# A change to a kernel

A Trainium2 kernel in Tile. Each change is traced through the code before it is run; then its result is given, and at the end why.

## The inputs

From the reference program:

~~~python
kernel_name = 'mk_recurrent_d1_jaxref_r8_4b7ec9'
def setup_inputs(seed: int=0):
    np.random.seed(seed)
    _w = jnp.asarray
    def _L0_attn_setup():
        import jax, jax.numpy as jnp
        import numpy as np
        import math
        B, L, D, H = (32, 64, 512, 32)
        HD = D // H
        key = jax.random.key(seed)
        ks = jax.random.split(key, 9)
        s = 1.0 / math.sqrt(D)
        return {'x': jax.random.normal(ks[0], (B, L, D), jnp.float32), 'Wq': jax.random.normal(ks[1], (D, D), jnp.float32) * s, 'bq': jax.random.normal(ks[2], (D,), jnp.float32) * s, 'Wk': jax.random.normal(ks[3], (D, D), jnp.float32) * s, 'bk': jax.random.normal(ks[4], (D,), jnp.float32) * s, 'Wv': jax.random.normal(ks[5], (D, D), jnp.float32) * s, 'bv': jax.random.normal(ks[6], (D,), jnp.float32) * s, 'Wo': jax.random.normal(ks[7], (D, D), jnp.float32) * s, 'bo': jax.random.normal(ks[8], (D,), jnp.float32) * s}
    _L0_attn_in = _L0_attn_setup()
    def _L0_ffn_setup():
        import jax, jax.numpy as jnp
        import numpy as np
        BATCH, TOK, DIM, OUT = (4, 256, 512, 512)
        E, R, TOP_K = (8, 16, 2)
        SCALING = 16.0 / R
        key = jax.random.key(seed)
        ks = jax.random.split(key, 6)
        return {'x': jax.random.normal(ks[0], (BATCH, TOK, DIM), dtype=jnp.float32), 'W_base': jax.random.normal(ks[1], (OUT, DIM), dtype=jnp.float32) / np.sqrt(DIM), 'b_base': jax.random.normal(ks[2], (OUT,), dtype=jnp.float32) * 0.01, 'W_gate': jax.random.normal(ks[3], (E, DIM), dtype=jnp.float32) * 0.01, 'A': jax.random.normal(ks[4], (E, R, DIM), dtype=jnp.float32) / np.sqrt(DIM), 'B': jax.random.normal(ks[5], (OUT, OUT // OUT * R * 0 + R), dtype=jnp.float32)[None].repeat(E, 0) * 0.0 + jax.random.normal(ks[5], (E, OUT, R), dtype=jnp.float32) * 0.02}
    _L0_ffn_in = _L0_ffn_setup()
    _d = {'L0_attn_x': _L0_attn_in['x'], 'L0_attn_Wq': _L0_attn_in['Wq'], 'L0_attn_bq': _L0_attn_in['bq'], 'L0_attn_Wk': _L0_attn_in['Wk'], 'L0_attn_bk': _L0_attn_in['bk'], 'L0_attn_Wv': _L0_attn_in['Wv'], 'L0_attn_bv': _L0_attn_in['bv'], 'L0_attn_Wo': _L0_attn_in['Wo'], 'L0_attn_bo': _L0_attn_in['bo'], 'L0_ffn_W_base': _L0_ffn_in['W_base'], 'L0_ffn_b_base': _L0_ffn_in['b_base'], 'L0_ffn_W_gate': _L0_ffn_in['W_gate'], 'L0_ffn_A': _L0_ffn_in['A'], 'L0_ffn_B': _L0_ffn_in['B']}
    _x0 = _d['L0_attn_x']
    _d['L0_attn_x'] = jax.random.normal(jax.random.fold_in(jax.random.key(seed), 1), (2, 1024, 512), dtype=_x0.dtype)
    del _x0
    return _d
~~~

## The kernel

This version passes the check below. Parts that the changes do not touch are left out, as marked.

~~~python
from contextlib import ExitStack
import concourse.bass as bass
import concourse.tile as tile
from concourse import mybir
# ... lines 5 to 10 stand in the diff
ALU = mybir.AluOpType
AX = mybir.AxisListType
PSUM = bass.MemoryType.PSUM
ENGINES = {getattr(mybir.EngineType, e) for e in ("PE", "DVE", "Activation", "Pool", "SP")}
P = 128
D = 512
H = 32
HD = 16
HP = 32
VS = HD + 1
VW = H * VS + HP - VS
NG = H // 4
KC = D // P
E = 8
R = 16
ER = E * R
# ... lines 27 to 30 left out
Z_LOW, Z_HIGH = 1.0e-20, 1.0e20
# ... lines 32 to 57 left out
def direct(ctx, tc, sound, x, wq, wk, wv, wo, wb, wa, wg, wB, bq, bk, bv, bo, bb, out):
    nc = tc.nc
    ve = Metered(nc.vector)
    NB, L, _ = x.shape
    C = 512
    NC = L // C
    TT = C // P
    ctx.enter_context(tc.manual_schedule(engines=ENGINES))
    cst = ctx.enter_context(tc.tile_pool(name="cst", bufs=1))
    sb = ctx.enter_context(tc.tile_pool(name="sb", bufs=2))
    small = ctx.enter_context(tc.tile_pool(name="small", bufs=3))
    ps_s = ctx.enter_context(tc.tile_pool(name="ps_s", bufs=2, space=PSUM))
    dram = ctx.enter_context(tc.tile_pool(name="dram", bufs=2, space=bass.MemoryType.DRAM))
    ps_mm = ctx.enter_context(tc.tile_pool(name="ps_mm", bufs=2, space=PSUM))
    ps_av = ctx.enter_context(tc.tile_pool(name="ps_av", bufs=2, space=PSUM))
    def chunk_tile(b, c):
        return sb.tile([P, TT, D], F32, tag="x", bufs=1, name=f"x_{b}_{c}")
# ... lines 75 to 77 left out
        nc.sync.dma_start(out=first[t], in_=x[0, t * P : (t + 1) * P, :])
    def load_qk(oc):
# ... lines 80 to 89 stand in the diff
        return t
    def load_b(src, name):
# ... lines 92 to 98 stand in the diff
    wv_sb = load_whole(wv, "wv")
    bv_sb = load_b(bv, "bv_sb")
    wqks.append(load_qk(1))
    wag_sb = cst.tile([P, KC, ER + E], F32, name="wag_sb")
    wB_sb = cst.tile([P, D], F32, name="wB_sb")
    bb_sb = cst.tile([P, D], F32, name="bb_sb")
# ... lines 105 to 116 left out
    ident = cst.tile([P, P], F32, name="ident")
    make_identity(nc, ident)
    warm = ps_mm.tile([P, D], F32, tag="mm", name="warm")
    for n in range(4 * WARM):
        nc.tensor.matmul(
            warm[:, n % 4 * P : n % 4 * P + P], lhsT=ident, rhs=ident, start=True, stop=True
# ... lines 123 to 130 stand in the diff
    for par in range(2):
        ve.tensor_reduce(
            half[:, par : par + 1],
            ident.rearrange("p (s a d) -> p a s d", a=2, d=HD)[:, par],
# ... lines 135 to 148 left out
    ones = cst.tile([P, 1], F32, name="ones")
    nc.gpsimd.memset(ones, 1.0)
    W = C // HD
    dens = cst.tile([P, NB * KC * NC - 1, W], F32, name="dens")
    rc_last = cst.tile([P, 2, TT, 4], F32, name="rc_last")
    MM = 0.853
# ... lines 155 to 161 stand in the diff
        for j in range(0, P, 32):
            nc.tensor.matmul(
                o[j : j + 32],
                lhsT=lhsT[:, j : j + 32] if len(lhsT.shape) == 2 else lhsT[:, j // 32],
                rhs=rhs,
                start=start,
                stop=stop,
            )
    def statistics(xs):
        nt = len(xs)
        mv = small.tile([P, TT, 2], F32, tag="mv", name="mv")
# ... lines 173 to 179 stand in the diff
        ve.tensor_scalar(rstd[:, 0:nt], mv[:, 0:nt, 1], LN_EPS, None, ALU.add)
        nc.gpsimd.tensor_tensor(
            rstd[:, 0:nt], rstd[:, 0:nt], mhalf.to_broadcast([P, nt]), ALU.pow
# ... lines 183 to 189 left out
    SQ = 32
    NS = P // SQ
    def layernorm_task(b, c):
# ... lines 193 to 201 left out
        tiles = [xt[:, t] for t in range(TT)]
        for _ in range(3 if b else 2):
# ... lines 204 to 210 left out
        xnT = sb.tile([P, KC, C], F32, tag="xnT", bufs=3, name=f"xnT_{b}_{c}")
        for k0 in range(0, KC, 2):
# ... lines 213 to 226 left out
            def place(k0=k0, scr=scr):
                for q in range(NS):
                    nc.sync.dma_start(
                        out=xnT[q * SQ : (q + 1) * SQ, k0 : k0 + 2].rearrange(
                            "d k (i m) -> d k i m", i=NS
                        ),
                        in_=scr[:, :, :, q].rearrange("i d k m -> d k i m"),
                    )
            later.append((now[0] + 1, place))
            for _ in range(0 if k0 else 1 + b):
                yield WAIT
        xnTs[b, c] = xnT
# ... lines 239 to 247 stand in the diff
            pt = mm_tile("pt_x")
            for k in range(KC):
                nc.tensor.transpose(
                    pt[:, k * P : (k + 1) * P], first[t][:, k * P : (k + 1) * P], ident
                )
            nc.scalar.copy(
# ... lines 254 to 256 left out
        def project_first(ps, w, t):
            cols = slice(t * P, (t + 1) * P)
            for k in range(KC):
                nc.tensor.matmul(
                    ps[:, cols], lhsT=w[:, k, :], rhs=xnT[:, k, cols], start=k == 0, stop=k == KC - 1
                )
# ... lines 263 to 266 left out
        def keys(t0, t1):
            cols = slice(t0 * P, t1 * P)
# ... lines 269 to 275 left out
        b_ps = mm_tile("b_ps")[:, 0 : 2 * KC]
        nc.tensor.transpose(b_ps, b_rows, ident[0 : 2 * KC, 0 : 2 * KC])
# ... lines 278 to 303 stand in the diff
        qk_begun.append((b, oc, c))
        pq = mm_tile("pq")
        for k in range(KC):
            matmul(
                pq, lhsT=wqks[oc][:, k, :], rhs=xnT[:, k, :], start=k == 0, stop=k == KC - 1
# ... lines 309 to 321 stand in the diff
            matmul(
                pk, lhsT=wqks[oc][:, KC + k, :], rhs=xnT[:, k, :], start=k == 0, stop=k == KC - 1
# ... lines 324 to 334 stand in the diff
            matmul(
                ps,
                lhsT=xnT[:, k, t * P : (t + 1) * P],
# ... lines 338 to 355 left out
        for _ in project(pv, b, i, wv_sb):
# ... lines 357 to 362 left out
        vs[b, i] = first_v[0][:, i]
        yield MM
    BK = C // 2
    PARTS = ("11", "21", "t2", "t3", "t1", "22", "t4")
    weights = {"v": (wv, bv_sb), "gate": (wb, bb_sb), "out": (wo, bo_sb)}
    groups = (
# ... lines 369 to 373 left out
        [("qk", 1, 1, 0), ("v", 1, 1), ("qk", 1, 1, 1)],
        [("out", 0, 1)],
        [("qk", 1, 0, 2), ("qk", 1, 0, 3), ("gate", 1, 0)],
        [("qk", 1, 1, 2), ("gate", 1, 1), ("qk", 1, 1, 3)],
        [("out", 1, 0)],
    )
# ... lines 380 to 386 stand in the diff
    qk_kept, qk_ready, qk_done = {}, {}, {}
    def four_sums(at, to):
        ve.tensor_tensor(to[1], at[0, 1], at[0, 0], ALU.subtract)
        yield PAUSE
        ve.tensor_tensor(to[3], at[1, 1], at[0, 1], ALU.subtract)
# ... lines 392 to 396 left out
    def combine_task(name, given=None):
        src, bias = weights[name]
        w = given or load_whole(src, f"w_{name}")
        for _ in range(0 if given else 3):
            yield WAIT
        at = {
            (i, j): w[:, 2 * i : 2 * i + 2, BK * j : BK * j + BK]
            for i in range(2) for j in range(2)
        }
        yield from four_sums(at, {int(t[1]): at[p] for t, p in IN_PLACE.items()})
        kept = dram.tile([P, KC, D], F32, tag=f"kept_{name}", bufs=1, name="kept")
# ... lines 408 to 411 left out
        for _ in range(2):
            yield WAIT
    def issue_parts():
        while issued[0] < len(parts) and issued[0] - used[0] < NWP:
# ... lines 416 to 420 left out
            w = sb.tile([P, 2, BK], F32, tag="wp", bufs=NWP, name=f"w{part}")
            if part[0] == "t":
                r, o = IN_PLACE[part]
                src = combined[name][:, 2 * r : 2 * r + 2, BK * o : BK * o + BK]
            else:
                r, o = (BK * (int(a) - 1) for a in part)
                src = weights[name][0][r : r + BK, o : o + BK].rearrange("(k p) o -> p k o", p=P)
            nc.sync.dma_start(out=w, in_=src)
            places[k, j], issued_at[k, j] = w, now[0]
# ... lines 430 to 450 stand in the diff
        name, b, c = stages[k][0:3]
        a = oTs[b, c] if name == "out" else xnTs[b, c]
        return lambda i, j: a[:, 2 * j : 2 * j + 2, BK * i : BK * i + BK]
    def sums_task(k):
        at = tokens(k)
# ... lines 456 to 459 left out
        def place(n):
            s[n] = sb.tile([P, 2, BK], F32, tag=f"sum{n}", bufs=1, name=f"asum{n}")
            return s[n]
# ... lines 463 to 473 left out
        sums[group], sums_at[group] = s, now[0]
# ... lines 475 to 479 left out
    def block_task(k, slot, final, more=None):
        name, b, c = stages[k]
        at = tokens(k)
        bias = weights[name][1]
# ... lines 484 to 555 left out
    def qk_blocks_task(k):
# ... lines 557 to 566 stand in the diff
            n = place[PARTS[made[k]]]
# ... lines 568 to 581 left out
        add(q[1], product("q7", s[2]), keys[0])
        yield MM
        p5 = product("q5", s[0])
        add(keys[0], p5, keys[0])
        add(keys[1], p5, q[1])
        yield MM
# ... lines 588 to 600 stand in the diff
        _, b, c = stages[k]
        vt = value_tile(b, c)
        for t in range(TT):
            vs[b, c * TT + t] = vt[:, t]
        hv = heads(vt)
        slot = lambda i, j: hv[:, 2 * i : 2 * i + 2, H // 2 * j : H // 2 * (j + 1), 0:HD]
# ... lines 607 to 609 left out
    def gate_task(k):
        _, b, c = stages[k]
        gt = sb.tile([P, TT, D], F32, tag="g", bufs=2, name=f"g_{b}_{c}")
        g = block_of(gt)
        def more(ps, i, j, start):
            for t in range(2):
                matmul(
                    ps[:, t * BK : t * BK + BK],
                    lhsT=hwTs[b, c][:, :, 2 * i + t],
                    rhs=wB_sb[:, BK * j : BK * j + BK],
                    start=start and t == 0,
# ... lines 621 to 633 stand in the diff
            gs[b, c * TT + t] = gt[:, t]
        g_tiles[b, c] = gt
    def out_task(k):
        _, b, c = stages[k]
# ... lines 638 to 640 left out
        def block(t, i, j):
            rows = slice(c * C + BK * i, c * C + BK * i + BK)
# ... lines 643 to 657 left out
    def routed_task(b, c):
        hl = hls.pop((b, c))
# ... lines 660 to 686 left out
        yield WAIT
        ve.tensor_tensor(pr, pr, r1, ALU.subtract)
        m2, r2 = top(pr, 2)
        ve.tensor_add(m1, m1, m2)
        ve.reciprocal(m1, m1)
# ... lines 692 to 701 stand in the diff
        yield PAUSE
        sq = sb.tile([P, NS, TT, SQ], F32, tag="sq", bufs=1, name="hsq")
        ve.transpose(
# ... lines 705 to 711 stand in the diff
        )
        def place():
            for q in range(NS):
                nc.sync.dma_start(
                    out=hwT[q * SQ : (q + 1) * SQ].rearrange("d i t r -> d i (t r)"),
                    in_=scr[:, :, q].rearrange("i d m -> d i m"),
                )
# ... lines 719 to 723 left out
    def route_task(b, c):
        hl = sb.tile([P, TT, ER + E], F32, tag="hl", bufs=1, name="hl")
# ... lines 726 to 733 left out
    def outputs(b, c):
        if (b, c) not in oTs:
            oTs[b, c] = sb.tile([P, KC, C], F32, tag="oT", name=f"oT_{b}_{c}")
        return oTs[b, c]
    def post(n, b, oc, c, avs):
# ... lines 739 to 743 left out
        back = dram.tile([2, 4, C], F32, tag="back", name="back")
        for par, t in enumerate((o, avs)):
            nc.sync.dma_start(
                out=den[par].rearrange("s j w -> s (j w)"), in_=t[HD - par :: HP]
            )
# ... lines 749 to 755 stand in the diff
            )
            ve.tensor_scalar(avs, avs, half[:, 1:2], None, ALU.mult)
            ve.scalar_tensor_tensor(o, o, half[:, 0:1], avs, ALU.mult, ALU.add)
# ... lines 759 to 761 left out
        def finish():
            rb = sb.tile([P, C], F32, tag="rb", bufs=1, name="rb")
# ... lines 764 to 766 left out
        wait = 0 if (b, oc, c) == units[-2] else 1
        later.append((n + 2, spread))
        if wait:
            patient.extend((merge, finish))
        later.append((n + 3 + wait, merge))
        later.append((n + 4 + wait, collect))
        later.append((n + 6 + wait, finish))
    def post_tile(b, oc, c, t, avs):
        pt2 = mm_tile("pt_o")[:, 0 : 2 * P].rearrange("p (a s r) -> p a s r", a=2, s=4)
# ... lines 776 to 782 stand in the diff
            ve.reciprocal(rc[:, a], pt2[:, a, :, HD - a])
            ve.tensor_tensor(
                heads[:, a],
                pt2[:, a, :, HD * a : HD * a + HD],
                rc[:, a].unsqueeze(2).to_broadcast([P, 4, HD]),
# ... lines 788 to 792 left out
    turns, turned, posts, posted, later, patient, last_out = [], [], {}, [], [], [], []
# ... lines 794 to 801 left out
    def turn_last(b, c, t):
        pt = mm_tile("pt_y")[:, 0:P]
# ... lines 804 to 810 stand in the diff
            out=xt, in_=x[b, c * C : (c + 1) * C].rearrange("(t p) d -> p t d", p=P)
        )
        for t in range(TT):
            bases[t] = xt[:, t]
        whole_wo.append(load_whole(wo, "wo"))
        while not all((b, c * TT + t) in gs for t in range(TT)):
# ... lines 817 to 828 stand in the diff
    def whole_task(b, c, t, hold=0):
        while t not in turned or normalized(b, c) < KC - 1:
            yield WAIT
        while now[0] < hold:
            yield WAIT
        po = mm_tile("po")
        for _ in project_out(po, b, c, t, 0, KC):
# ... lines 836 to 838 left out
    def most_task(b, c, t):
# ... lines 840 to 846 stand in the diff
    def rest_task(b, c, t):
        list(last_in_range())
        while t not in turned:
            yield WAIT
# ... lines 851 to 862 left out
    def in_range(ok, flat, low, high):
        ve.tensor_scalar(ok, flat, high, None, ALU.is_le)
        yield
        ve.scalar_tensor_tensor(ok, flat, low, ok, ALU.is_ge, ALU.mult)
        yield
    fine = small.tile([P, NF], F32, tag="fine", bufs=1, name="fine")
    def last_in_range():
        yield from in_range(
            fine[:, 2:NF], rc_last.rearrange("p a t s -> p (a t s)"), 1.0 / Z_HIGH, 1.0 / Z_LOW
# ... lines 872 to 881 stand in the diff
        for par in range(2):
            steps += [[(par, kt, 0, C, 0)] for kt in range(k0 + 1)]
            steps.append([(par, k0 + 1, P, C - P, 0), (par, k0 + 3, C - P, P, C - P)])
# ... lines 885 to 888 left out
    def last_steps(c):
        k0, w = c * TT, C - P
        steps = []
        for par in range(2):
# ... lines 893 to 897 left out
        keys = [k0 + TT - 1] + list(range(k0 + TT - 1))
        pieces = [(par, kt, w, P, i % 4 * P) for par in range(2) for i, kt in enumerate(keys)]
        return steps + [pieces[n : n + 4] for n in range(0, len(pieces), 4)]
    units = [(b, oc, c) for b in range(NB) for oc in range(KC) for c in range(NC)]
    for n in range(1, 2 * KC * NB, 4):
        units[n], units[n + 1] = units[n + 1], units[n]
    plan, starts = [], {}
    for u in units:
# ... lines 906 to 912 stand in the diff
            self.due, self.steps, self.cost, self.after = due, steps, cost, after
            self.takes, self.frees, self.uses = dict(takes), dict(frees), uses
# ... lines 915 to 947 left out
    def stage(task, what, due, cost, takes, uses, ready, frees=()):
# ... lines 949 to 964 left out
    for b in range(NB):
        for c in range(NC):
            s0 = starts[b, 0, c]
            xn = [("xnT", b, c)]
            if not b and not c:
                room["x"] -= 1
                Task(1, first_task(), 8 * MM, takes={"xnT": 1, "qT": 1, "kT": 1}, uses=xn)
            else:
                Task(
                    s0 - 12 if b else -9, layernorm_task(b, c), 0.0, after=s0 - (40 if c == 0 else 30) if b else -9,
                    takes={"x": 1, "xnT": 1}, frees={"x": 1},
# ... lines 976 to 991 stand in the diff
                room["v"] -= 1
                for t in range(TT):
                    Task(
                        s0 + (1, 3, 5, 3)[t], v_task(b, t), 4 * MM, uses=xn + [("xnT", "wv")],
# ... lines 996 to 1063 left out
    tasks.sort(key=lambda x: x.due)
    total = sum(x.cost for x in tasks)
# ... lines 1066 to 1072 stand in the diff
        if not 0 < n < len(plan):
            return free - begins
        if plan[n - 1][3] and plan[n - 1][0] != units[-1]:
# ... lines 1076 to 1080 left out
    def mask_time(n):
        _, _, c = plan[n][0]
# ... lines 1083 to 1088 left out
    def fill(n):
        nonlocal spent
        now[0], begun_at = n, spent
# ... lines 1092 to 1116 left out
        while True:
# ... lines 1118 to 1135 left out
            if cost is None or cost is WAIT:
                task.waiting = True
                active.clear()
            else:
                spent += cost
# ... lines 1141 to 1146 stand in the diff
            later.remove(x)
            x[1]()
        for x in [x for x in tasks if not x.cost]:
# ... lines 1150 to 1156 left out
            x.waiting = said is WAIT
        clock[0] = begins
        issue_parts()
        for _ in range(1 if active or len(plan) - 5 < n < len(plan) else 2):
# ... lines 1161 to 1163 left out
    for n in range(starts[units[-1]], len(plan)):
        for par, kt, q0, _, _ in plan[n][1]:
            last_pieces.setdefault((par, q0 == C - P), []).append((n, kt, q0))
    def scores(n):
# ... lines 1168 to 1187 stand in the diff
        if cols:
# ... lines 1189 to 1203 stand in the diff
        (b, oc, c), pieces, is_first, is_last = plan[n]
        if is_first:
            avs_now.clear()
        ends = (b, oc, c) == units[-1]
        closed = []
        for par, kt, q0, w, col in pieces:
# ... lines 1210 to 1213 left out
            if ends:
                group = par, q0 == C - P
                start, stop = last_pieces[group][0] == (n, kt, q0), last_pieces[group][-1] == (n, kt, q0)
                if stop:
                    closed.append(group)
            for s in range(4):
                h = 8 * oc + 2 * s + par
# ... lines 1221 to 1227 stand in the diff
        ve.ready = clock[0] + 2.0
        if ends:
            for par, late_ones in closed:
                o = avs_now[par]
                if late_ones:
                    if not avs_last:
                        avs_last.append(sb.tile([P, 2, P], F32, tag="rb", bufs=1, name="avs"))
# ... lines 1235 to 1252 left out
    pts = {}
    for n, ((b, oc, c), _, _, is_last) in enumerate(plan):
        pts[n] = scores(n)
# ... lines 1256 to 1294 left out
):
    nc = tc.nc
    NB, L, _ = x.shape
    NCH = L // 256
    cst = ctx.enter_context(tc.tile_pool(name="cst", bufs=1))
    sb = ctx.enter_context(tc.tile_pool(name="sb", bufs=2))
    small = ctx.enter_context(tc.tile_pool(name="small", bufs=3))
    ps_s = ctx.enter_context(tc.tile_pool(name="ps_s", bufs=2, space=PSUM))
    ps_mm = ctx.enter_context(tc.tile_pool(name="ps_mm", bufs=2, space=PSUM))
    ps_tr = ctx.enter_context(tc.tile_pool(name="ps_tr", bufs=1, space=PSUM))
# ... lines 1305 to 1322 left out
    bq_sb = load_b(bq, "bq_sb")
    wk_sb = load_w(wk, D, "wk_sb", nc.scalar)
    bk_sb = load_b(bk, "bk_sb")
# ... lines 1326 to 1361 left out
        kt = cst.tile([P, H, HP], F32, name=f"ktok{n}")
# ... lines 1363 to 1367 left out
        st = small.tile([P, 6], F32, tag="st", name="st")
# ... lines 1369 to 1371 left out
        ve = small.tile([P, 1], F32, tag="ve", name="ve")
# ... lines 1373 to 1375 left out
        xn = sb.tile([P, D], F32, tag="xn", bufs=1, name="xn")
        nc.vector.tensor_scalar(xn, xt, mv[:, 0:1], rstd, ALU.subtract, ALU.mult)
        pt = ps_tr.tile([P, D], F32, tag="tr", name="pt_x")
        for k in range(KC):
            nc.tensor.transpose(pt[:, k * P : (k + 1) * P], xn[:, k * P : (k + 1) * P], ident)
        xnT = sb.tile([P, KC, P], F32, tag="xnT", name="xnT")
        nc.scalar.copy(xnT.rearrange("p k t -> p (k t)"), pt)
        return xnT
    def project(ps, xnT, w, stop=True):
# ... lines 1385 to 1389 left out
        ph = ps_mm.tile([P, D], F32, tag="mm", name="ph")
# ... lines 1391 to 1422 left out
        hw = sb.tile([P, E, R], F32, tag="hw", name="hw")
# ... lines 1424 to 1429 left out
        pt = ps_tr.tile([P, D], F32, tag="tr", name="pt_h")
        nc.tensor.transpose(pt[:, 0:P], hw.rearrange("p e r -> p (e r)"), ident)
        hwT = sb.tile([P, P], F32, tag="hwT", name="hwT")
# ... lines 1433 to 1435 left out
        for half in range(2):
# ... lines 1437 to 1448 left out
    def front(b, c):
        if c == 0:
            batch[b] = {"kT": [], "v": []}
        kTs, vs = batch[b]["kT"], batch[b]["v"]
# ... lines 1453 to 1455 left out
        kT = sb.tile([P, NG, 256], F32, tag="kT", bufs=5, name=f"kT_{b}_{c}")
        kTs.append(kT)
        qT = sb.tile([P, NG, 256], F32, tag="qT", name=f"qT_{b}_{c}")
        gs = []
        for i in (2 * c, 2 * c + 1):
# ... lines 1461 to 1464 left out
            pq = ps_mm.tile([P, D], F32, tag="mm", name="pq")
# ... lines 1466 to 1471 left out
            pk = ps_mm.tile([P, D], F32, tag="mm", name="pk")
# ... lines 1473 to 1484 left out
            for g in range(NG):
# ... lines 1486 to 1520 left out
                    pv = ps_mm.tile([P, D], F32, tag="mm", name="pv")
# ... lines 1522 to 1532 left out
                elif g == 3:
                    hwT = routed(xnT)
                elif g == 5:
                    pb = ps_mm.tile([P, D], F32, tag="mm", name="pb")
                    project(pb, xnT, wb_sb, stop=False)
# ... lines 1538 to 1544 stand in the diff
                    nc.vector.reciprocal(eg, eg)
                    nc.gpsimd.tensor_tensor(gt, gt, eg, ALU.mult)
                    gs.append(gt)
                yield
            transposed_heads(qtok, qT, cols)
            yield
        return qT, gs
    def back(b, c, qT, gs, step):
        kTs, vs = batch[b]["kT"], batch[b]["v"]
        otok = sb.tile([P, 2, D], F32, tag="otok", bufs=1, name="otok")
        for g in range(NG):
            av = ps_av.tile([P, 256], F32, tag="av", name="av")
            for t in range(c + 1):
                n = 384 if t == c else 512
                ss = [ps_s.tile([P, 2, 512], F32, tag="s", name=f"s2{p}") for p in range(2)]
                for half in range(2):
                    q0 = P if t == c and half else 0
                    for j in range(4):
                        rows = slice(32 * j, 32 * j + HD + 1)
# ... lines 1564 to 1582 left out
                    pt = sb.tile([P, 2, 512], F32, tag="pt", bufs=4, name="pt")
# ... lines 1584 to 1603 left out
            rc = small.tile([P, 2, 4], F32, tag="rc", name="rc")
# ... lines 1605 to 1612 left out
        for t in range(2):
            i = 2 * c + t
            pt = ps_tr.tile([P, D], F32, tag="tr", name="pt_y")
            for k in range(KC):
                nc.tensor.transpose(
                    pt[:, k * P : k * P + P], otok[:, t, k * P : k * P + P], ident
                )
            oT = sb.tile([P, KC, P], F32, tag="oT", name="oT")
# ... lines 1621 to 1627 stand in the diff
            nc.sync.dma_start(out=out[b, i * P : (i + 1) * P, :], in_=y)
# ... lines 1629 to 1644 left out
    for n, (b, c) in enumerate(chunks):
        qT, gs = cur.rest()
# ... lines 1647 to 1649 left out
_OUT = (2, 1024, 512)
def kernel(**inputs):
# ... lines 1652 to 1676 left out
    for name, a in laid.items():
        a = _np.ascontiguousarray(a)
        arrays[f"in_{name}_dram"] = a
        args.append(
            nc.dram_tensor(
# ... lines 1682 to 1684 left out
    args.append(nc.dram_tensor("out_0_dram", _OUT, _mybir.dt.float32, kind="ExternalOutput").ap())
# ... lines 1686 to 1689 left out
~~~

## The check

Each version is built for the chip and then run in the instruction-level simulator with its race detector on. The run must end, and the outputs must be finite and agree with the reference within bounds. A version can fail by a data race, a semaphore race, a deadlock, NaN or inf, wrong values, a read of memory that it has not written, or a refusal by the build. The simulator fills memory that was never written with NaN and refuses most reads of bytes that still belong to an earlier tile. Tile gives a tile its slot at its first write; tiles of one tag take their slots in the order in which the code first writes them, while other ready work may be reordered; a deadlock over slots is found when the kernel is built.

## Change 1, to the kernel above

~~~diff
--- before.py
+++ after.py
@@ -5,6 +5,7 @@
 from concourse.masks import make_identity
 from concourse._compat import with_exitstack
 F32 = mybir.dt.float32
+F32R = mybir.dt.float32r
 BF16 = mybir.dt.bfloat16
 I32 = mybir.dt.int32
 AF = mybir.ActivationFunctionType
@@ -80,10 +81,18 @@
         t = sb.tile([P, 4 * KC, P], F32, tag="wqk", bufs=2, name=f"wqk{oc}")
         for n, src in enumerate((wq, wk)):
             nc.sync.dma_start(
-                out=t[:, n * KC : n * KC + KC],
+                out=t[:, (2 + n) * KC : (3 + n) * KC],
                 in_=src.rearrange("(kc p) o -> p kc o", p=P)[:, :, oc * P : oc * P + P],
             )
         return t
+    def pair_up(t):
+        raw, paired = (
+            t[:, i * KC : (i + 2) * KC].rearrange("p k o -> p (k o)") for i in (2, 0)
+        )
+        nc.scalar.copy(
+            paired.rearrange("p (g r a) -> p g a r", a=2, r=HD),
+            raw.rearrange("p (g a r) -> p g a r", a=2, r=HD),
+        )
     def load_whole(src, name):
         t = sb.tile([P, KC, D], F32, tag="xnT", bufs=3, name=name)
         nc.sync.dma_start(out=t, in_=src.rearrange("(kc p) o -> p kc o", p=P))
@@ -92,7 +101,7 @@
         t = cst.tile([P, D], F32, name=name)
         nc.sync.dma_start(out=t, in_=src.partition_broadcast(P))
         return t
-    b_rows = cst.tile([2 * KC, P], F32, name="b_rows")
+    b_rows = sb.tile([2 * KC, P], F32, tag="hl", bufs=1, name="b_rows")
     nc.scalar.dma_start(out=b_rows[0:KC], in_=bq.rearrange("(kc p) -> kc p", p=P))
     nc.scalar.dma_start(out=b_rows[KC : 2 * KC], in_=bk.rearrange("(kc p) -> kc p", p=P))
     wqks = [load_qk(0)]
@@ -123,8 +132,9 @@
         )
     b_sb = cst.tile([P, 2 * KC], F32, name="b_sb")
     bq_sb, bk_sb = b_sb[:, 0:KC], b_sb[:, KC : 2 * KC]
-    bq_half = cst.tile([P, 2, KC], F32, name="bq_half")
     b_less = cst.tile([P, KC], F32, name="b_less")
+    b_pair = cst.tile([P, 2 * KC], F32, name="b_pair")
+    PAIRED = [HD * (i % 2) + i // 2 for i in range(HP)]
     mhalf = cst.tile([P, 1], F32, name="mhalf")
     nc.gpsimd.memset(mhalf, -0.5)
     half = cst.tile([P, 2], F32, name="half")
@@ -155,7 +165,7 @@
     WAIT = object()
     PAUSE = object()
     turned_at, now = {}, [0]
-    xns, xnTs, kTs, qTs, vs, gs, oTs = {}, {}, {}, {}, {}, {}, {}
+    xns, xnTs, kTs, qTs, vs, gs, oTs, kfs = {}, {}, {}, {}, {}, {}, {}, []
     def mm_tile(name):
         return ps_mm.tile([P, D], F32, tag="mm", name=name)
     def matmul(o, lhsT, rhs, start, stop):
@@ -173,7 +183,7 @@
         for t, xt in enumerate(xs):
             if t:
                 yield PAUSE
-            st = small.tile([P, 6], F32, tag="st", name="st")
+            st = small.tile([P, 6], F32, tag="st", bufs=2, name="st")
             ve.bn_stats(out=st, in_=xt)
             ve.bn_aggr(out=mv[:, t], in_=st)
         rstd = small.tile([P, TT], F32, tag="rstd", name="rstd")
@@ -239,9 +249,10 @@
         turned_at[b, c] = now[0]
     def first_task():
         xnT = sb.tile([P, KC, C], F32, tag="xnT", bufs=3, name="xnT_0_0")
-        qT = sb.tile([P, 2, C], F32, tag="qT", bufs=3, name="qT_0_0_0")
-        kT = sb.tile([P, C], F32, tag="kT", bufs=4, name="kT_0_0_0")
-        xnTs[0, 0], qTs[0, 0, 0], kTs[0, 0, 0] = xnT, qT, kT
+        qT = sb.tile([P, 2, C], F32, tag="qT", bufs=2, name="qT_0_0_0")
+        kT = sb.tile([P, C], F32, tag="kf", bufs=2, name="kf_0_0_0")
+        xnTs[0, 0], qTs[0, 0, 0] = xnT, qT
+        kfs.append(kT)
         pq = ps_av.tile([P, C], F32, tag="av", name="pq_first")
         pk = ps_av.tile([P, C], F32, tag="av", name="pk_first")
         def turn(t):
@@ -278,26 +289,34 @@
         nc.scalar.copy(b_sb, b_ps)
         s2 = yield from statistics(first[2 : 3])
         transform(1, s1)
-        project_first(pq, wqks[0][:, 0:KC], 0)
+        project_first(pq, wqks[0][:, 2 * KC : 3 * KC], 0)
         s3 = yield from statistics(first[3 : 4])
         transform(2, s2)
-        project_first(pk, wqks[0][:, KC:], 0)
+        project_first(pk, wqks[0][:, 3 * KC :], 0)
         transform(3, s3)
         room["x"] += 1
         keys(0, 1)
-        project_first(pq, wqks[0][:, 0:KC], 1)
-        project_first(pq, wqks[0][:, 0:KC], 2)
-        project_first(pq, wqks[0][:, 0:KC], TT - 1)
+        project_first(pq, wqks[0][:, 2 * KC : 3 * KC], 1)
+        project_first(pq, wqks[0][:, 2 * KC : 3 * KC], 2)
+        project_first(pq, wqks[0][:, 2 * KC : 3 * KC], TT - 1)
         queries(0)
         queries(1)
-        for par in range(2):
-            ve.tensor_scalar(bq_half[:, par], bq_sb, half[:, par : par + 1], None, ALU.mult)
-        ve.tensor_tensor(b_less, bq_sb, bk_sb, ALU.subtract)
-        project_first(pk, wqks[0][:, KC:], 1)
+        ve.stream_shuffle(b_pair, b_sb, PAIRED)
+        ve.tensor_tensor(b_less, b_pair[:, 0:KC], b_pair[:, KC:], ALU.subtract)
+        project_first(pk, wqks[0][:, 3 * KC :], 1)
         yield 6 * MM
-        project_first(pk, wqks[0][:, KC:], 2)
-        project_first(pk, wqks[0][:, KC:], 3)
+        project_first(pk, wqks[0][:, 3 * KC :], 2)
+        project_first(pk, wqks[0][:, 3 * KC :], 3)
         keys(1, TT)
+        kTs[0, 0, 0] = sb.tile([P, 2, C], F32R, tag="kT", bufs=4, name="kT_0_0_0")
+        low = sb.tile([P, C], F32, tag="rb", bufs=1, name="low_0_0_0")
+        def apart():
+            ve.stream_shuffle(low, kT, PAIRED)
+            split_keys(kTs[0, 0, 0], low, low)
+            later.append((now[0] + 1, lambda: place_keys(kTs[0, 0, 0], low)))
+        later.append((0, lambda: pair_up(wqks[1])))
+        later.append((3, lambda: pair_up(wqks[0])))
+        later.append((3, apart))
         yield 2 * MM
     def qk_task(b, oc, c):
         xnT = xnTs[b, c]
@@ -309,13 +328,8 @@
             )
             if k < KC - 1:
                 yield MM
-        qT = sb.tile([P, 2, C], F32, tag="qT", bufs=3, name=f"qT_{b}_{oc}_{c}")
-        for par in range(2):
-            nc.scalar.activation(
-                qT[:, par], pq, AF.Identity, bias=bq_half[:, par, oc : oc + 1],
-                scale=half[:, par : par + 1],
-            )
-        qTs[b, oc, c] = qT
+        qf = sb.tile([P, C], F32, tag="qf", bufs=1, name=f"qf_{b}_{oc}_{c}")
+        nc.scalar.activation(qf, pq, AF.Identity, bias=b_pair[:, oc : oc + 1])
         yield MM
         pk = mm_tile("pk")
         for k in range(KC):
@@ -324,11 +338,35 @@
             )
             if k < KC - 1:
                 yield MM
-        kT = sb.tile([P, C], F32, tag="kT", bufs=4, name=f"kT_{b}_{oc}_{c}")
-        nc.scalar.activation(kT, pk, AF.Identity, bias=bk_sb[:, oc : oc + 1])
-        kTs[b, oc, c] = kT
+        kf = sb.tile([P, C], F32, tag="kf", bufs=2, name=f"kf_{b}_{oc}_{c}")
+        nc.scalar.activation(kf, pk, AF.Identity, bias=b_pair[:, KC + oc : KC + oc + 1])
         qk_done[b, oc, c] = now[0]
-        yield MM
+        splits.append((now[0], lambda: split(b, oc, c, qf, kf, 0)))
+        yield MM
+    def split_keys(kT, kf, low):
+        nc.scalar.activation(kT, kf.unsqueeze(1).to_broadcast([P, 2, C]), AF.Copy)
+        ve.tensor_tensor(low, kf, kT[:, 0].bitcast(F32), ALU.subtract)
+    def place_keys(kT, low):
+        for par in range(2):
+            nc.sync.dma_start(out=kT[1 - par :: 2, par].bitcast(F32), in_=low[par::2])
+    def split(b, oc, c, qf, kf, wait=1):
+        qT = sb.tile([P, 4, C], F32R, tag="qT", bufs=2, name=f"qT_{b}_{oc}_{c}")
+        kT = sb.tile([P, 2, C], F32R, tag="kT", bufs=4, name=f"kT_{b}_{oc}_{c}")
+        split_keys(kT, kf, kf)
+        high = qT.rearrange("p (a h) c -> p a h c", a=2)[:, :, 0]
+        nc.scalar.activation(high, qf.unsqueeze(1).to_broadcast([P, 2, C]), AF.Copy)
+        ve.tensor_tensor(qT[:, 1], qf, qT[:, 0].bitcast(F32), ALU.subtract)
+        nc.scalar.activation(qT[:, 3], qT[:, 1].bitcast(F32), AF.Copy)
+        qTs[b, oc, c], kTs[b, oc, c] = qT, kT
+        def place():
+            place_keys(kT, kf)
+            for par in range(2):
+                both = qT[:, 2 * par : 2 * par + 2].bitcast(F32)
+                nc.sync.dma_start(out=both[1 - par :: 2], in_=both[par::2])
+        if wait:
+            later.append((now[0] + wait, place))
+        else:
+            place()
     def project(ps, b, i, w, stop=True):
         xnT, t = xnTs[b, i // TT], i % TT
         for k in range(KC):
@@ -380,7 +418,7 @@
     stages = [x for group in groups for x in group]
     group_of = {x: n for n, group in enumerate(groups) for x in group}
     parts = [(k, j) for k, x in enumerate(stages) if x[0] != "qk" for j in range(len(PARTS))]
-    NWP = 6
+    NWP = 3
     places, used, issued = {}, [0], [0]
     combined, kept_at, b_diff, sums, sums_at, issued_at, ended = {}, {}, {}, {}, {}, {}, [0]
     made = [0] * len(stages)
@@ -430,21 +468,23 @@
             issued[0] += 1
     def qk_weights_task(n):
         oc = n % KC
-        if n >= 2:
-            wqks.append(load_qk(oc))
-        w = wqks[n]
-        sums = w[:, 2 * KC :]
         if n >= KC:
-            nc.sync.dma_start(out=sums, in_=qk_kept[oc])
+            wqks.append(sb.tile([P, 4 * KC, P], F32, tag="wqk", bufs=2, name=f"wqk{oc}"))
+            nc.sync.dma_start(out=wqks[n], in_=qk_kept[oc])
         else:
-            for _ in range(3 if n >= 2 else 0):
+            if n >= 2:
+                wqks.append(load_qk(oc))
+                for _ in range(3):
+                    yield WAIT
+                pair_up(wqks[n])
                 yield WAIT
+            w = wqks[n]
             yield from four_sums(
                 {(i, j): w[:, 4 * j + 2 * i : 4 * j + 2 * i + 2] for i in range(2) for j in range(2)},
-                {t: sums[:, 2 * t - 2 : 2 * t] for t in range(1, 5)},
-            )
-            qk_kept[oc] = dram.tile([P, 2 * KC, P], F32, tag=f"kept_qk{oc}", bufs=1, name="kept")
-            nc.sync.dma_start(out=qk_kept[oc], in_=sums)
+                {t: w[:, 2 * KC + 2 * t - 2 : 2 * KC + 2 * t] for t in range(1, 5)},
+            )
+            qk_kept[oc] = dram.tile([P, 4 * KC, P], F32, tag=f"kept_qk{oc}", bufs=1, name="kept")
+            nc.sync.dma_start(out=qk_kept[oc], in_=w)
         qk_ready[n] = now[0] + (2 if n >= KC else 0)
         yield WAIT
     def tokens(k):
@@ -557,10 +597,10 @@
         _, b, c, oc = stages[k]
         at, w = tokens(k), wqks[b * KC + oc]
         qk_begun.append((b, oc, c))
-        qT = sb.tile([P, 2, C], F32, tag="qT", bufs=3, name=f"qT_{b}_{oc}_{c}")
-        kT = sb.tile([P, C], F32, tag="kT", bufs=4, name=f"kT_{b}_{oc}_{c}")
-        q, keys = ([t[:, i * BK : i * BK + BK] for i in range(2)] for t in (qT[:, 0], kT))
-        less, bias = b_less[:, oc : oc + 1], bk_sb[:, oc : oc + 1]
+        qf = sb.tile([P, C], F32, tag="qf", bufs=1, name=f"qf_{b}_{oc}_{c}")
+        kf = sb.tile([P, C], F32, tag="kf", bufs=2, name=f"kf_{b}_{oc}_{c}")
+        q, keys = ([t[:, i * BK : i * BK + BK] for i in range(2)] for t in (qf, kf))
+        less, bias = b_less[:, oc : oc + 1], b_pair[:, KC + oc : KC + oc + 1]
         place = {"11": 0, "21": 2, "12": 4, "22": 6, "t1": 8, "t2": 10, "t3": 12, "t4": 14}
         def product(name, a):
             ps = mm_tile(name)[:, 0:BK]
@@ -588,13 +628,8 @@
         add(keys[0], product("q3", s[3]), keys[0])
         yield MM
         add(q[1], product("q4", at(1, 1)), q[1], less)
-        def apart():
-            for par in (1, 0):
-                nc.scalar.activation(
-                    qT[:, par], qT[:, 0], AF.Copy, scale=half[:, par : par + 1]
-                )
-        later.append((now[0] + 1, apart))
-        qTs[b, oc, c], kTs[b, oc, c], qk_done[b, oc, c] = qT, kT, now[0]
+        splits.append((now[0] + 1, lambda: split(b, oc, c, qf, kf)))
+        qk_done[b, oc, c] = now[0]
         ended[0] += 1
         yield MM
     def values_task(k):
@@ -621,13 +656,13 @@
                     stop=t == 1,
                 )
         def final(i, j):
-            sg = sb.tile([P, 2, BK], F32, tag="tmp", name="sg")
+            for x in [x for x in later if x[1].__name__ == "multiply"]:
+                later.remove(x)
+                x[1]()
+            sg = sb.tile([P, 2, BK], F32, tag="tmp", bufs=1, name="sg")
             nc.scalar.activation(sg, g(i, j), AF.Tanh, scale=0.5)
             def multiply():
                 ve.scalar_tensor_tensor(g(i, j), sg, 1.0, g(i, j), ALU.add, ALU.mult)
-            for x in [x for x in later if x[1].__name__ == "multiply"]:
-                later.remove(x)
-                x[1]()
             later.append((now[0] + 1, multiply))
         yield from block_task(k, g, final, more)
         for t in range(TT):
@@ -692,10 +727,10 @@
         ve.tensor_add(r1, r1, r2)
         ve.tensor_tensor(r1, r1, over(m1), ALU.mult)
         yield WAIT
-        hw = sb.tile([P, TT, ER], F32, tag="hw", bufs=1, name="hw")
+        hw = hl[:, :, 0:ER]
         ve.tensor_tensor(
             hw.rearrange("p t (e r) -> p t e r", e=E),
-            hl[:, :, 0:ER].rearrange("p t (e r) -> p t e r", e=E),
+            hw.rearrange("p t (e r) -> p t e r", e=E),
             r1.unsqueeze(3).to_broadcast([P, TT, E, R]),
             ALU.mult,
         )
@@ -705,7 +740,7 @@
             out=sq.rearrange("p q t r -> p t q r"),
             in_=hw.rearrange("p t (q d) -> p t q d", q=NS),
         )
-        hwT = sb.tile([P, NS, TT, SQ], F32, tag="hwT", bufs=2, name="hwT")
+        hwT = sb.tile([P, NS, TT, SQ], F32, tag="hwT", bufs=1, name="hwT")
         scr = dram.tile([NS, SQ, NS, TT * SQ], F32, tag="hscr", name="hscr")
         nc.sync.dma_start(
             out=scr.rearrange("i d q m -> (i d) (q m)"), in_=sq.rearrange("p q t r -> p (q t r)")
@@ -749,7 +784,7 @@
         def spread():
             nc.sync.dma_start(out=dens[:, u], in_=den.rearrange("a s j w -> (a s j) w"))
         def merge():
-            rc = small.tile([P, W], F32, tag="rc", name="rc")
+            rc = small.tile([P, W], F32, tag="rc", bufs=1, name="rc")
             ve.reciprocal(rc, dens[:, u])
             nc.sync.dma_start(
                 out=back.rearrange("a s (j w) -> (a s j) w", w=W), in_=rc
@@ -776,7 +811,7 @@
         for a in avs:
             nc.tensor.transpose(pt2[:, a].rearrange("p s r -> p (s r)"), avs[a], ident)
         if not last_out:
-            last_out.append(sb.tile([P, TT, P], F32, tag="hw", bufs=1, name="olast"))
+            last_out.append(sb.tile([P, TT, P], F32, tag="qf", bufs=1, name="olast"))
         rc = rc_last[:, :, t]
         heads = last_out[0][:, t].rearrange("p (s a d) -> p a s d", s=4, a=2)
         for a in avs:
@@ -804,7 +839,7 @@
         nc.tensor.transpose(pt, last_out[0][:, t], ident)
         nc.scalar.copy(oTs[b, c][:, KC - 1, t * P : t * P + P], pt)
         turned.append(t)
-    bases, whole_wo = {}, []
+    bases, whole_wo, splits = {}, [], []
     def bases_task(b, c):
         xt = sb.tile([P, TT, D], F32, tag="xnT", bufs=3, name="x_last")
         nc.sync.dma_start(
@@ -817,12 +852,12 @@
             yield WAIT
         for t in range(TT):
             yield WAIT
-            y = sb.tile([P, D], F32, tag="tmp", name="y")
+            y = sb.tile([P, D], F32, tag="rb", bufs=1, name="y")
             ve.scalar_tensor_tensor(y, bo_sb, 0.5, gs[b, c * TT + t], ALU.mult, ALU.mult)
             ve.tensor_tensor(bases[t], bases[t], y, ALU.add)
     def finish_tile(b, c, t, po):
         i = c * TT + t
-        y = sb.tile([P, D], F32, tag="tmp", name="y")
+        y = sb.tile([P, D], F32, tag="tmp", bufs=1, name="y")
         ve.scalar_tensor_tensor(y, po, 0.5, gs.pop((b, i)), ALU.mult, ALU.mult)
         ve.tensor_tensor(y, y, bases[t], ALU.add)
         nc.sync.dma_start(out=out[b, i * P : (i + 1) * P, :], in_=y)
@@ -840,7 +875,7 @@
         po = mm_tile("po")
         for _ in project_out(po, b, c, t, 0, KC - 1):
             yield MM
-        y, g = sb.tile([P, D], F32, tag="tmp", name="y"), gs[b, c * TT + t]
+        y, g = sb.tile([P, D], F32, tag="tmp", bufs=1, name="y"), gs[b, c * TT + t]
         ve.scalar_tensor_tensor(y, po, 0.5, g, ALU.mult, ALU.mult)
         ve.tensor_tensor(bases[t], bases[t], y, ALU.add)
         yield MM
@@ -872,10 +907,10 @@
         )
     def test_task(u0, u1, at):
         n = (u1 - u0) * W
-        ok = sb.tile([P, D], F32, tag="tmp", name="ok")[:, 0:n]
-        for _ in in_range(ok, dens[:, u0:u1].rearrange("p u w -> p (u w)"), Z_LOW, Z_HIGH):
-            yield WAIT
+        ok = sb.tile([P, D], F32, tag="rb", bufs=1, name="ok")[:, 0:n]
+        list(in_range(ok, dens[:, u0:u1].rearrange("p u w -> p (u w)"), Z_LOW, Z_HIGH))
         ve.tensor_reduce(fine[:, at : at + 1], ok, AX.X, ALU.min)
+        yield WAIT
     def unit_steps(c):
         k0 = c * TT
         steps = []
@@ -906,7 +941,7 @@
         starts[u] = len(plan)
         steps = unit_steps(u[2]) if u != units[-1] else last_steps(u[2])
         plan += [(u, s, n == 0, n == len(steps) - 1) for n, s in enumerate(steps)]
-    room = {"x": 1, "xnT": 2, "qT": 3, "kT": 4, "v": 3, "hl": 1, "hwT": 2, "g": 2}
+    room = {"x": 1, "xnT": 2, "qT": 2, "kT": 4, "v": 3, "hl": 1, "hwT": 1, "g": 2, "acc": 1}
     users = {}
     class Task:
         def __init__(self, due, steps, cost, after=-9, takes=(), ready=None, frees=(), uses=()):
@@ -976,16 +1011,16 @@
                 )
             turned_ = lambda u=(b, c): now[0] > turned_at.get(u, now[0]) + 3
             for oc in range(KC):
-                takes = {"qT": 1, "kT": 1}
+                takes = {"acc": 1}
                 if (b, oc, c) in units[1:3]:
                     Task(
-                        starts[b, oc, c] - 1, qk_task(b, oc, c), 8 * MM, takes=takes, uses=xn,
+                        starts[b, oc, c] - (1 if c else 2), qk_task(b, oc, c), 8 * MM, takes=takes, uses=xn,
                         ready=lambda u=units[units.index((b, oc, c)) - 1], t=turned_: u in qk_begun
-                        and t(),
+                        and t() and (u == units[0] or now[0] >= starts[units[1]]),
                     )
                 elif oc or b or c:
                     stage(
-                        qk_blocks_task, ("qk", b, c, oc), starts[b, oc, c] - 2, 7 * MM, takes, xn,
+                        qk_blocks_task, ("qk", b, c, oc), starts[b, oc, c] - 4, 7 * MM, takes, xn,
                         turned_,
                     )
             if not b and not c:
@@ -1066,7 +1101,7 @@
     last_work = 13 * MM
     spent = 0.0
     late, active = [], []
-    SV = 2.08
+    SV = 1.65
     clock = [15.0]
     def late_by(n, begins, more):
         free = ve.free + more
@@ -1141,6 +1176,13 @@
         ve.ready = 0.0
         begins = clock[0] + max(2.3, SV + spent - begun_at)
         enough = lambda: late_by(n + 1, begins, 0.65) > 0
+        for x in [x for x in splits if x[0] <= n]:
+            if room["qT"] and room["kT"]:
+                splits.remove(x)
+                room["qT"] -= 1
+                room["kT"] -= 1
+                room["acc"] += 1
+                x[1]()
         for x in [x for x in later if x[0] <= n]:
             if x[0] == n and x[1] in patient and enough():
                 continue
@@ -1168,20 +1210,26 @@
         (b, oc, c), pieces, _, _ = plan[n]
         ss = [ps_s.tile([P, 2, C], F32, tag="s", name=f"s{p}") for p in range(2)]
         for m, (par, kt, q0, w, col) in enumerate(pieces):
-            kT = kTs[b, oc, kt // TT]
-            for s in range(4):
-                rows = slice(32 * s, 32 * s + 32)
-                nc.tensor.matmul(
-                    ss[s // 2][:, s % 2, col : col + w],
-                    lhsT=kT[rows, kt % TT * P : kt % TT * P + P],
-                    rhs=qTs[b, oc, c][rows, par, q0 : q0 + w],
-                    start=m == 0,
-                    stop=m == len(pieces) - 1,
-                )
-        pt = sb.tile([P, 4, C], F32, tag="pt", name="pt")
+            first_unit = (b, oc, c) == units[0]
+            halves = 1 if first_unit else 2
+            keys = kfs[0] if first_unit else kTs[b, oc, kt // TT][:, par]
+            q = qTs[b, oc, c]
+            for half_ in range(halves):
+                for s in range(4):
+                    rows = slice(32 * s, 32 * s + 32)
+                    nc.tensor.matmul(
+                        ss[s // 2][:, s % 2, col : col + w],
+                        lhsT=keys[rows, kt % TT * P : kt % TT * P + P],
+                        rhs=q[rows, halves * par + half_, q0 : q0 + w],
+                        start=m + half_ == 0,
+                        stop=m == len(pieces) - 1 and half_ == halves - 1,
+                    )
+        pts = []
         for pair in range(2):
-            nc.scalar.activation(pt[:, 2 * pair : 2 * pair + 2], ss[pair], AF.Exp, scale=0.25)
-        return pt
+            pt = sb.tile([P, 2, C], F32, tag="pt", bufs=3, name="pt")
+            nc.scalar.activation(pt, ss[pair], AF.Exp, scale=0.25)
+            pts.append(pt)
+        return pts
     def masked(n, pt):
         (b, oc, c), pieces, _, _ = plan[n]
         cols = [col for _, kt, q0, _, col in pieces if kt * P == c * C + q0]
@@ -1189,15 +1237,14 @@
             gap = cols[-1] - cols[0]
             for pair in range(2):
                 ve.ready = clock[0] + 2.0 + pair
-                hs = slice(2 * pair, 2 * pair + 2)
                 if gap == C // 2:
-                    d = pt[:, hs].rearrange("p h (m q) -> p h m q", m=2)[:, :, :, 0:P]
+                    d = pt[pair].rearrange("p h (m q) -> p h m q", m=2)[:, :, :, 0:P]
                     mask = causal.unsqueeze(1).unsqueeze(1).to_broadcast([P, 2, 2, P])
                 elif gap:
-                    d = pt[:, hs].rearrange("p h (m q) -> p h m q", q=P)[:, :, 0::3, :]
+                    d = pt[pair].rearrange("p h (m q) -> p h m q", q=P)[:, :, 0::3, :]
                     mask = causal.unsqueeze(1).unsqueeze(1).to_broadcast([P, 2, 2, P])
                 else:
-                    d = pt[:, hs, cols[0] : cols[0] + P]
+                    d = pt[pair][:, :, cols[0] : cols[0] + P]
                     mask = causal.unsqueeze(1).to_broadcast([P, 2, P])
                 ve.tensor_tensor(d, d, mask, ALU.mult)
     def values(n, pt):
@@ -1221,7 +1268,7 @@
                 nc.tensor.matmul(
                     avs_now[par][32 * s : 32 * s + 32, q0 : q0 + w],
                     lhsT=vs[b, kt][:, h * VS - HD * par : h * VS - HD * par + HP],
-                    rhs=pt[:, s, col : col + w],
+                    rhs=pt[s // 2][:, s % 2, col : col + w],
                     start=start,
                     stop=stop,
                 )
@@ -1538,7 +1585,7 @@
                     nc.tensor.matmul(pb, lhsT=hwT, rhs=wB_sb, start=False, stop=True)
                     gt = sb.tile([P, D], F32, tag="g", bufs=4, name=f"g_{b}_{i}")
                     nc.vector.tensor_add(gt, pb, bb_sb)
-                    eg = sb.tile([P, D], F32, tag="tmp", name="eg")
+                    eg = sb.tile([P, D], F32, tag="tmp", bufs=1, name="eg")
                     nc.gpsimd.tensor_scalar(eg, gt, -87.0, None, ALU.max)
                     nc.scalar.activation(eg, eg, AF.Exp, scale=-1.0)
                     nc.gpsimd.tensor_scalar(eg, eg, 1.0, None, ALU.add)
@@ -1621,7 +1668,7 @@
             nc.scalar.copy(oT.rearrange("p k t -> p (k t)"), pt)
             po = ps_mm.tile([P, D], F32, tag="mm", name="po")
             project(po, oT, wo_sb)
-            y = sb.tile([P, D], F32, tag="tmp", name="y")
+            y = sb.tile([P, D], F32, tag="tmp", bufs=1, name="y")
             nc.vector.tensor_add(y, po, bo_sb)
             nc.gpsimd.tensor_tensor(y, y, gs[t], ALU.mult)
             nc.gpsimd.tensor_tensor(y, y, xs[b, i], ALU.add)
~~~

### Trace

1. Hunks in order.
 - F32R dtype name. `load_qk` now writes blocks 8..15 of the 16-block wqk tile, and `pair_up` writes blocks 0..7.
 - `b_rows` moves to sb tag "hl". `bq_half` goes; `b_pair` and `PAIRED` arrive. `st` gets bufs 2.
 - `first_task`: qT `[P,2,C]` with bufs 2, keys in tag "kf", kT_0_0_0 as F32R `[P,2,C]`, `low` in "rb", three `later` entries.
 - `qk_task`/`qk_blocks_task` write qf/kf; `split` makes qT `[P,4,C]` and kT `[P,2,C]`. NWP goes 6 to 3.
 - `qk_weights_task` keeps all 16 blocks.
 - `final` runs the pending multiply first; tmp becomes bufs 1. hw lies in hl; hwT bufs 1; rc bufs 1.
 - olast uses "qf"; y of bases and ok use "rb".
 - room gains acc; due times and SV change; `fill` serves `splits`.
 - `scores` has two halves and pt as 3 tiles of `[P,2,C]`. The fallback's tmp becomes bufs 1.

2. Does the pairing agree between weights, bias and shuffle? `pair_up` reads `p (g a r)` and writes `p (g r a)`, so column 16a+r of each 32-group goes to 2r+a. `PAIRED[i] = HD*(i%2)+i//2`: output partition 2r+a takes 16a+r. For i=3 both give source 17. `b_pair` and `low` use the same map; projected outputs inherit it from the weight columns. `less` subtracts the paired columns and the key bias is `b_pair[:, KC + oc]`. Consistent.

3. Is the split product the right score? kT[:, par] starts as the rounded k on all partitions; `kT[1 - par :: 2, par]` then receives `low[par::2]`, 64 partitions each. Partition 2r+par holds high and 2r+1-par holds low of the same head and dim. qT blocks 0 and 2 hold q high, 1 and 3 hold q low; `both[1-par::2]` receives `both[par::2]`, so both parities hold head par. Half 0 gives (kh+kl)·qh, half 1 gives (kh+kl)·ql. Par 1 indexes 2*1+half = 2, 3. The sum is q·k of one head and no longer needs zeroed rows.

4. Are partition steps of 2 legal? They occur only in DMAs. The Trainium skill demands a single-row partition step of compute engines' operands; for DMA it forbids partition steps in later dims, and here the step is in dim 0. Compute operands take `[rows]` with 32 consecutive partitions. Source and destination of one DMA name disjoint partitions.

5. `split_keys(kT, kf, kf)`: ACT writes kT from kf, then DVE writes kf = kf - kT[:,0] in place at the same index. The key DMA comes later in the code and rewrites kT through tracked tiles. The unrounded `low` goes through a F32 bitcast into an F32R tile; a remainder after rounding has few significant bits, so little is lost when it is read as F32R. Whether the builder objects to such a producer is not shown.

6. PSUM flags: `start=m + half_ == 0` is true only for m=0, half 0. That clears the bank's bits. Half 1 on the same columns accumulates; a second piece at col 384 finds clear bits, overwrites, then accumulates. ss[s//2][:, s%2] is a separate bank for each s, so the four row tiles never share a bank. This holds.

7. First unit: `halves = 1`, keys `kfs[0]`, q index `par` of the `[P,2,C]` F32 tile, both unpaired, from raw blocks 8..11 and 12..15. Both operands are F32. Good. The second kf slot goes to unit 1; unit 2 takes whichever slot is free, perhaps that of `kfs[0]`. Its readers are unit 0's scores and `apart` at step 3; `now[0] >= starts[units[1]]` keeps the unit-2 task behind those scores.

8. Is kT_0_0_0 filled before use? `apart` at 3 and `place_keys` a step later; unit (0,0,1) is third in the order. `pair_up(wqks[0])` at 3 also precedes that projection. `pair_up(wqks[1])` is in `later` at 0, and `fill` serves `later` after the task loop, so unit 1's projection must not start in that same fill. It is gated by `t()`: more than 3 steps after turned_at. Where turned_at[0,0] is set is left out, so whether the gate prevents an early start is not shown.

9. Slots of qf (1), kf (2): a task takes acc, and only `splits` gives it back, after both qT and kT have room. qT has two slots for the current and the next unit. Block tasks are due at starts-4, split one step later, placing one later still, which leaves time. unit 2's `split` has wait 0 and places at once. Late lambdas capture generator locals, which do not change.

10. pt: scores(n) writes two of three slots. If values(n-1) is issued after scores(n), exp pair 1 of step n waits for values(n-1) to finish with pair 0. Could filler on PE sit between and wait on an ACT copy behind that exp? ACT would wait on values, values would be behind filler, and filler behind ACT: a cycle. The order of `fill` and `values` is in lines left out. This remains the chief open risk.

11. tmp with one slot: a new sg is written after the pending multiply, because `final` now drains it before `sb.tile`. `ok` and bases' y moved to "rb", so they cannot fall between a tanh and its multiply. The other printed users, finish_tile and most_task, come at the end.

12. rb with one slot: `low` spans steps 3 to 4, before any finish (n+7 after the first unit). `ok` is written and reduced without a yield; y likewise. avs_last spans the end of the last unit, and the finish of units[-2] comes 6 steps in. No printed user lands inside it.

13. hw inside hl: multiplied in place with identical indices; `ve.transpose` reads it later in the same task. The logits are columns 128..135, untouched. b_rows in "hl" is read by the transpose in `first_task`, ahead of any route. olast in "qf" is first written after the last split.

14. Weights: for n >= KC the tile is filled from all 16 kept blocks. For n 2, 3 raw arrives, `pair_up` reads it, then four_sums overwrites 8..15; Tile orders that. Good.

15. Space per partition: qT +4, kT +8, kf +4, qf +2, wp -6, tmp -2, hw -2, hwT -2, pt -4, b_rows -0.5 KiB, small rc/st less: about +1 KiB. The full total cannot be formed from the printed lines. `Metered.stream_shuffle` is also not visible.

16. Weighing: the arithmetic, pairing, PSUM flags and slot moves all close. The riskiest new access is kT's rows rewritten by DMA before scores, closed by tracked tiles and `later.append((now[0] + wait, place))`. What is left is a slot cycle over pt (D), then space or an F32R rule (H). The forecast is a pass.

Verdict before the run: it passes the check (chance of passing: 69 in 100).

### Result

The version passed the check. It also gave the right result on a Trainium2 chip.

## Why change 1 passed

A near version deadlocked:

~~~text
DeadlockException: Deadlock detected!
Tile ok_6846 (needed by I-6847, InstTensorScalarPtr from kernel.py::46) is waiting for a slot of tag 'tmp' of pool 'sb' (bufs=1); all of that tag's slots are held by sg_6832.
Tile wt3_7039 (needed by I-7040, InstDMACopy from kernel.py::458) is waiting for a slot of tag 'wp' of pool 'sb' (bufs=3); all of that tag's slots are held by w11_6698, w21_6700, wt2_6793.
Tile q7_6917 (needed by I-6918, InstMatmult from kernel.py::163) is waiting for a slot of tag 'mm' of pool 'ps_mm' (bufs=2); all of that tag's slots are held by q2_6870, q6_6880.
[cut]
~~~

From that version to this one (the hunks that bear on the fault; 10 others are left out):

~~~diff
--- before.py
+++ after.py
@@ -843,5 +853,5 @@
         for t in range(TT):
             yield WAIT
-            y = sb.tile([P, D], F32, tag="tmp", bufs=1, name="y")
+            y = sb.tile([P, D], F32, tag="rb", bufs=1, name="y")
             ve.scalar_tensor_tensor(y, bo_sb, 0.5, gs[b, c * TT + t], ALU.mult, ALU.mult)
             ve.tensor_tensor(bases[t], bases[t], y, ALU.add)
@@ -898,8 +908,8 @@
     def test_task(u0, u1, at):
         n = (u1 - u0) * W
-        ok = sb.tile([P, D], F32, tag="tmp", bufs=1, name="ok")[:, 0:n]
-        for _ in in_range(ok, dens[:, u0:u1].rearrange("p u w -> p (u w)"), Z_LOW, Z_HIGH):
-            yield WAIT
+        ok = sb.tile([P, D], F32, tag="rb", bufs=1, name="ok")[:, 0:n]
+        list(in_range(ok, dens[:, u0:u1].rearrange("p u w -> p (u w)"), Z_LOW, Z_HIGH))
         ve.tensor_reduce(fine[:, at : at + 1], ok, AX.X, ALU.min)
+        yield WAIT
     def unit_steps(c):
         k0 = c * TT
~~~

The easiest break is the single "tmp" slot. `final` writes `sg` by a Tanh activation and only queues `multiply` in `later`, so `sg` keeps the slot until a later DVE instruction reads it.

In the near version `test_task` also took `ok` from "tmp" with `bufs=1`. If that task's first write falls in the gap, the DVE write of `ok` needs the slot, while the `multiply` that would free it stands behind it in code order. The message names this pair: `ok_6846` waits for 'tmp', held by `sg_6832`. The waits for 'wp' and 'mm' are likely followers: blocked DVE adds leave products and weight parts unreleased.

Here `ok` is `tag="rb"`, and `list(in_range(...))` with the reduce issues all its work before a yield. The `y` in `bases_task` moved to "rb" too. Between two gate blocks, `final` issues any pending `multiply` before taking the next `sg`.

The rule that one tag's slots are filled in code order comes from the statement of Tile under "The check"; the blocked slot comes from the message. The ten other differing hunks are not printed, so what they change cannot be read here.

The trace in hindsight. The forecast was right. Step 11 decided it: "`ok` and bases' y moved to "rb", so they cannot fall between a tanh and its multiply", with step 12 covering the new tag. Step 16, however, named the DMA rewrite of kT as the riskiest access, which the near run does not point to. Steps 8, 10, 12 and 13 leaned on left-out scheduling lines. The result settles the doubts of step 10 (the three-slot pt cycle), step 5 (whether the builder accepts the F32R bitcast) and step 15 (space, `stream_shuffle`) for this version. The trace did not ask whether `four_sums` for `wqks[0]`, which overwrites raw blocks 8..15, comes after `pair_up(wqks[0])`; the correct result answers that.

To carry over. When a tag is cut to one slot under `manual_schedule`, list every tile of that tag whose last reader is deferred, and check that no other tile of the tag can be written first, on any engine, before that reader is issued.
